# A change to a kernel

A Trainium2 kernel in raw Bass. Each change is traced through the code before it is run; then its result is given, and at the end why.

## The inputs

From the reference program:

~~~python
kernel_name = 'mk_prb_d2_jaxref_r8_b79b87'
~~~

The reference program's inputs, by name, type and shape:

~~~text
L0_attn_x: float32 [2, 2048, 256]
L0_attn_norm1_w: float32 [256]
L0_attn_wq: float32 [256, 128]
L0_attn_wk: float32 [256, 128]
L0_attn_wv: float32 [256, 256]
L0_attn_gk_w1: float32 [256, 16]
L0_attn_gk_w2: float32 [16, 128]
L0_attn_gk_b: float32 [128]
L0_attn_wg: float32 [256, 256]
L0_attn_gnorm_w: float32 [32]
L0_attn_wo: float32 [256, 256]
L0_attn_ffn_norm_w: float32 [256]
L0_attn_w_gate: float32 [256, 704]
L0_attn_w_up: float32 [256, 704]
L0_attn_w_down: float32 [704, 256]
L0_ffn_gate_w: float32 [14, 256]
L0_ffn_cls_w: float32 [14, 256]
L0_ffn_extra_scale: float32 [14]
L0_ffn_extra_bias: float32 [14]
L0_ffn_wg: float32 [14, 176, 256]
L0_ffn_wu: float32 [14, 176, 256]
L0_ffn_wd: float32 [14, 256, 176]
L0_ffn_sg: float32 [352, 256]
L0_ffn_su: float32 [352, 256]
L0_ffn_sd: float32 [256, 352]
L1_attn_norm_w: float32 [256]
L1_attn_in_proj_w: float32 [6448, 256]
L1_attn_conv_w: float32 [3072, 4]
L1_attn_conv_b: float32 [3072]
L1_attn_dt_bias: float32 [48]
L1_attn_A_log: float32 [48]
L1_attn_D_param: float32 [48]
L1_attn_inner_norm_w: float32 [3072]
L1_attn_out_proj_w: float32 [256, 3072]
L1_attn_conv_state: float32 [1, 3072, 3]
L1_attn_ssm_state: float32 [1, 48, 128, 64]
L1_ffn_router_w: float32 [256, 16]
L1_ffn_gate_w: float32 [16, 256, 96]
L1_ffn_up_w: float32 [16, 256, 96]
L1_ffn_down_w: float32 [16, 96, 256]
~~~

## The kernel

This version passes the check below. Parts that the changes do not touch are left out, as marked.

~~~python
from contextlib import ExitStack
import concourse.bass as bass
from concourse import mybir
F32 = mybir.dt.float32
F32R = mybir.dt.float32r
U32 = mybir.dt.uint32
I32 = mybir.dt.int32
ACT = mybir.ActivationFunctionType
ALU = mybir.AluOpType
AX = mybir.AxisListType
P = 128
B, T, D = 2, 2048, 256
KD = D // P
TS = 512
NS = T // TS
NJ = TS // P
# ... lines 17 to 25 left out
NCT = DI // P
NR = 4
MLP_W = 2 * KD * P + D
MP_IN, MP_OUT = 2 * KD * P, D
MP_VEC = MP_IN + MP_OUT
MP_CS = MP_VEC + 8
# ... lines 32 to 43 left out
def mm3(pe, out, w, x, first=True, last=True):
# ... lines 45 to 48 left out
class Phase:
# ... lines 50 to 55 left out
    def clear(self):
        first = self.pool[0].num
# ... lines 58 to 63 left out
    act.activation(out, x, ACT.Ln, bias=eps).then_inc(ph[name + "_ln"], 1)
    need(act, ph, **{name + "_ln": 1})
    act.activation(out, out, ACT.Exp, scale=-0.5).then_inc(ph[name], 1)
def program(nc, xT, table, gla_w, gla_wo, wbc, moe0, ffn0, moe1, mamba, a_dram, outT):
    ctx = ExitStack()
    with ctx:
        pool = [ctx.enter_context(nc.semaphore(f"sig{i}")) for i in range(118)]
        assert [s.num for s in pool] == list(range(pool[0].num, pool[0].num + len(pool)))
        def sb(name, shape, dt=F32, where=ctx):
            return where.enter_context(nc.sbuf_tensor(name, shape, dt))
        bank = ctx.enter_context(nc.psum_tensor("bank", [P, 8, TS], F32))
        tab = sb("tab", [P, TABLE_W])
        def col(name):
            a, b = _cols[name]
            return tab[:, a:b]
# ... lines 79 to 91 left out
        ea_drams = tuple(nc.dram_tensor(f"ea_scratch{b}", (HM, T), F32, kind="Internal").ap() for b in range(B))
# ... lines 93 to 123 left out
def places(dve, p, n0, E, NG, one, pick, comb, ranks, sums, tmp, past, numbers, count, found, base, out):
# ... lines 125 to 132 left out
    blocks, upto_b, first, starts, parts = (count[:, i] for i in range(5))
# ... lines 134 to 178 left out
def layer0(nc, pool, bank, xT, gla_w, gla_wo, ffn0, m_dram, ffn_dram, wi_dram, wo_dram, acc_dram, moe0, rows_dram,
           sorted_dram, disp, swdge, col, colk):
    G = B * NS
# ... lines 182 to 185 left out
    MLP, RF = MLP_W, 3
    with ExitStack() as own:
        def sb(name, shape, dt=F32):
            return own.enter_context(nc.sbuf_tensor("l0_" + name, shape, dt))
        w_hi, w_lo = sb("gw_hi", [P, KD, 768], F32R), sb("gw_lo", [P, KD, 768], F32R)
        wo_hi, wo_lo = sb("gwo_hi", [P, KD, D], F32R), sb("gwo_lo", [P, KD, D], F32R)
        state = sb("state", [P, 2, D])
# ... lines 193 to 195 left out
        ph = Phase(nc, pool)
# ... lines 197 to 241 left out
        x_tok = xo[:].rearrange("p k t -> p (k t)").rearrange("p (j d) -> p j d", d=D)
# ... lines 243 to 248 left out
        s_raw, s_out = sb("s_raw", [P, MP_CS]), sb("s_out", [P, 2 * MLP], F32R)
        ph = Phase(nc, pool)
# ... lines 251 to 253 left out
        def done(eng, name, g, per=1):
            if g >= 0:
                eng.wait_ge(ph[name], (g + 1) * per)
        def has(g):
            return 0 <= g < G
# ... lines 259 to 277 left out
        BEATS = range(-1, G + 2)
        with nc.Block(no_gpsimd_drain=True) as block:
            @block.sync
            def _(sp):
# ... lines 282 to 317 left out
                for k in BEATS:
                    a, c, f = k, k - 1, k - 2
                    fetch(split_of(k, 0))
                    if has(k - 3):
                        bb, ts = at(k - 3)
# ... lines 323 to 331 left out
                    if has(a + 1) and a >= 0:
                        bb, ts = at(a + 1)
# ... lines 334 to 352 left out
                bb, ts = at(G - 1)
# ... lines 354 to 575 left out
            def _(act):
# ... lines 577 to 600 left out
                def high(n):
# ... lines 602 to 606 left out
                    act.activation(s_out[:, 0:w], s_raw[:, 0:w], ACT.Copy).then_inc(ph["high"], 1)
                def tanh_gate(f, t):
# ... lines 609 to 611 left out
                    act.activation(su[:, n % 2], bank[:, 4, :], ACT.Tanh, scale=0.5).then_inc(ph["th"], 1)
                def hidden_high(f, t):
# ... lines 614 to 616 left out
                    act.activation(u_hi[:, n % 2], su[:, n % 2], ACT.Copy).then_inc(ph["u_hi"], 1)
                def high_part(out, src):
                    return act.activation(out, src, ACT.Copy)
                for k in BEATS:
                    a, c, f = k, k - 1, k - 2
                    if has(a):
# ... lines 623 to 625 left out
                        act.activation(lowrank, bank[0:LR, 4, :], ACT.Copy).then_inc(ph["rank"], 1)
# ... lines 627 to 629 left out
                        act.activation(rt["gate"][:], lg[:, :, E0:2 * E0], ACT.Tanh, scale=0.5).then_inc(ph["rgate"], 1)
                    high(split_of(k, 0))
                    if has(a):
# ... lines 633 to 636 left out
                        act.activation(g_l[:], bank[:, 4, :], ACT.Abs, bias=col("gk_b")).then_inc(ph["absz"], 1)
                        done(act, "absz", a)
                        act.activation(g_l[:], g_l[:], ACT.Exp, scale=-1.0).then_inc(ph["e1"], 1)
                        done(act, "xt", a)
                        done(act, "yms", a - 2)
                        act.activation(xo[:].rearrange("p k t -> p (k t)"),
                                       bank[:, 4:6, :].rearrange("p j d -> p (j d)"), ACT.Copy).then_inc(ph["x_tok"], 1)
                        done(act, "v_ps", a)
                        done(act, "o_ps", (a - 2) * NC0 + NC0 - 1)
                        act.activation(v[:, a % 2].rearrange("p j d -> p (j d)"),
                                       bank[:, 4:6, :].rearrange("p j d -> p (j d)"), ACT.Copy).then_inc(ph["v"], 1)
# ... lines 648 to 653 left out
                    if has(a):
                        done(act, "gate_ps", a)
                        done(act, "og", a - 2)
                        act.activation(sgate[:, a % 2], bank[:, 4:6, :], ACT.Tanh, scale=0.5).then_inc(ph["tgate"], 1)
                    if has(f):
                        tanh_gate(f, 0)
                    if has(c):
                        done(act, "hms", c)
                        act.activation(hs[:], bank[:, 6:8, :], ACT.Ln, bias=col("eps6")).then_inc(ph["hr_ln"], 1)
                    if has(a):
                        done(act, "e1", a)
                        act.activation(g_l[:], g_l[:], ACT.Ln, bias=1.0).then_inc(ph["l1"], 1)
                    if has(c):
                        exp_of(hs[:], "hr", c)
                    if has(a):
# ... lines 669 to 671 left out
                        act.activation(eb[:], cum[:], ACT.Exp, scale=1.0 / GNORM).then_inc(ph["eb"], 1)
# ... lines 673 to 680 left out
                    if has(a):
                        done(act, "ke", a - 1)
                        act.activation(enb[:], cum[:], ACT.Exp, scale=-1.0 / GNORM).then_inc(ph["enb"], 1)
                        done(act, "rest", a)
                        act.activation(rest[:], rest[:], ACT.Exp, scale=1.0 / GNORM).then_inc(ph["el"], 1)
# ... lines 686 to 721 left out
            def _(pl):
                def masked(c, n):
# ... lines 724 to 726 left out
                    pl.tensor_tensor(qb[:, n % 4], qe[:, n * CH:(n + 1) * CH].unsqueeze(1).broadcast_to([P, H0, CH]),
                                     col("headmask").unsqueeze(2).broadcast_to([P, H0, CH]), ALU.mult).then_inc(ph["qb"], 1)
# ... lines 729 to 745 left out
                def low(n):
# ... lines 747 to 752 left out
                    pl.tensor_tensor(s_out[:, w:2 * w], s_raw[:, 0:w], s_out[:, 0:w].bitcast(F32), ALU.subtract).then_inc(ph["low"], 1)
# ... lines 754 to 783 left out
            def _(dve):
                def advance(c, n):
# ... lines 786 to 788 left out
                    if n == NC0 - 1 and c % NS == NS - 1:
                        dve.memset(state[:, (n + 1) % 2], 0.0).then_inc(ph["state"], 1)
                    else:
                        dve.scalar_tensor_tensor(state[:, (n + 1) % 2], state[:, n % 2],
                                                 eb[:, (n + 1) * CH - 1:(n + 1) * CH], um[:, n % 2],
                                                 ALU.mult, ALU.add).then_inc(ph["state"], 1)
                def core(c, j):
# ... lines 796 to 799 left out
                    dve.tensor_tensor(am[:], bank[:, 6, :].rearrange("p (h c) -> p h c", h=H0),
                                      col("causal64").unsqueeze(1).broadcast_to([P, H0, CH]), ALU.mult).then_inc(ph["am"], 1)
# ... lines 802 to 833 left out
                def wide(t):
                    return t.broadcast_to([P, NJ, E0])
# ... lines 836 to 851 left out
                def choose(a):
# ... lines 853 to 860 left out
                    dve.tensor_tensor(rt["bi"][:, :, 0:E0], rt["pr"][:, :, 0:E0],
                                      col("bias0").unsqueeze(1).broadcast_to([P, NJ, E0]), ALU.add).then_inc(ph["biased"], 1)
                    dve.tensor_tensor(rt["sh"][:, :, 0:E0], rt["pr"][:, :, 0:E0],
                                      col("scale0").unsqueeze(1).broadcast_to([P, NJ, E0]), ALU.mult).then_inc(ph["scaled"], 1)
# ... lines 865 to 873 left out
                    io = col("iota")[:, 0:E0].unsqueeze(1).broadcast_to([P, NJ, E0])
                    js = slice(a * NJ, (a + 1) * NJ)
# ... lines 876 to 906 left out
                def decay_sum(a):
# ... lines 908 to 917 left out
                    dve.tensor_tensor(rest[:].rearrange("p (c t) -> p c t", c=NC0),
                                      c3[:, :, CH - 1:CH].broadcast_to([P, NC0, CH]), c3, ALU.subtract).then_inc(ph["rest"], 1)
                def out_norm(c):
                    done(dve, "hr", c)
                    done(dve, "yms", c - 1)
# ... lines 923 to 955 left out
                def attention_sum(c):
# ... lines 957 to 960 left out
                    dve.tensor_tensor(base[:, c % 3], bank[:, 0:2, :], base[:, c % 3], ALU.add).then_inc(ph["acc"], 1)
# ... lines 962 to 964 left out
                def scale_out(n):
                    if n is None or n < NT - 1:
                        return
                    if n == NT - 1:
                        done(dve, "low", n - 1)
                        dve.memset(s_raw[:], 0.0).then_inc(ph["s_zero"], 1)
# ... lines 971 to 977 stand in the diff
                    scale_out(split_of(k, 0))
                    if has(c):
                        core(c, 1)
# ... lines 981 to 1025 left out
                    if has(f):
                        done(dve, "down", f * NT + NT - 1)
                        dve.tensor_tensor(base[:, f % 3], bank[:, 6:8, :], base[:, f % 3], ALU.add).then_inc(ph["evac"], 1)
# ... lines 1029 to 1037 left out
def experts(nc, pool, bank, moe0, sorted_dram, out_dram, disp, col):
# ... lines 1039 to 1041 left out
    with ExitStack() as own:
        def sb(name, shape, dt=F32, where=own):
            return where.enter_context(nc.sbuf_tensor("ex_" + name, shape, dt))
        gu_hi, gu_lo = sb("gu_hi", [P, E0, KD, GU], F32R), sb("gu_lo", [P, E0, KD, GU], F32R)
        wd_hi, wd_lo = sb("wd_hi", [HH, E0, 2, D], F32R), sb("wd_lo", [HH, E0, 2, D], F32R)
        RG = 4
        with ExitStack() as setup:
            raw = sb("raw", [P, RG, 2 * KD * P], F32, setup)
# ... lines 1050 to 1053 left out
            def tile_of(i, k):
                return raw[:, i % RG, 2 * k * P:2 * (k + 1) * P].rearrange("p (m c) -> p m c", m=2)[:, :, 0:E0 * Q]\
                    .rearrange("p m (e f) -> p m e f", e=E0)
            with nc.Block(no_gpsimd_drain=True) as block:
                @block.sync
                def _(sp):
                    for i in range(NI):
                        if i >= RG:
                            sp.wait_ge(ph["low"], 2 * (i - RG + 1))
                        sp.dma_start(raw[:, i % RG, :], moe0[i, :, 0:2 * KD * P]).then_inc(ph[f"raw{i % RG}"], 16)
# ... lines 1064 to 1068 left out
                def _(act):
                    for i in range(NI):
                        act.wait_ge(ph[f"raw{i % RG}"], (i // RG + 1) * 16)
                        for k in range(KD):
                            act.activation(columns(gu_hi, i, k), tile_of(i, k), ACT.Copy).then_inc(ph["high"], 1)
                        if i % NI2 == NI2 - 1:
                            h = i // NI2
                            act.wait_ge(ph[f"down{h}"], NI2 * 16)
                            act.activation(wd_hi[:, :, h, :], wd_raw[:, :, h, :], ACT.Copy).then_inc(ph["down_high"], 1)
# ... lines 1078 to 1089 left out
        with ExitStack() as blocks:
# ... lines 1091 to 1096 left out
            XT, UG, HT, OUT = 0, 2, 4, 6
            ph = Phase(nc, pool)
            def done(eng, name, n):
                if n >= 0:
                    eng.wait_ge(ph[name], n + 1)
            def has(n):
                return 0 <= n < NB
            def rows(n):
                return slice(n * P, (n + 1) * P)
            BEATS = range(-2, NB + 3)
            with nc.Block(no_gpsimd_drain=True) as block:
# ... lines 1108 to 1125 left out
                def _(pe):
                    expert = {}
                    def turn(n):
                        pe.wait_ge(ph[f"x{n % RX}"], (n // RX + 1) * 16)
                        done(pe, "x_lo", n - 2)
                        for k in range(KD):
                            i = pe.transpose(bank[:, XT + n % 2, k * P:(k + 1) * P], x[:, n % RX, k * P:(k + 1) * P], col("ident"))
# ... lines 1133 to 1178 left out
                def _(act):
# ... lines 1180 to 1184 left out
                    def tanh(n):
                        done(act, "gu", n)
                        done(act, "gated", n - 2)
                        act.activation(th[:, n % 2], bank[:, UG + n % 2, 0:IN0], ACT.Tanh, scale=0.5).then_inc(ph["th"], 1)
# ... lines 1189 to 1193 left out
                    def out(n):
# ... lines 1195 to 1197 left out
                        act.activation(y[:, n % RO], bank[:, OUT + n % 2, 0:D], ACT.Copy).then_inc(ph["y"], 1)
# ... lines 1199 to 1233 left out
def front(nc, pool, bank, wbc, acc_dram, rows_out, sorted_dram, f_dram, a_drams, ea_drams, dec_dram, disp, disp1, swdge,
          st, x_all, col, colk):
    G = B * NS
    NG = NS * NJ
    with ExitStack() as own:
        def sb(name, shape, dt=F32):
            return own.enter_context(nc.sbuf_tensor("fr_" + name, shape, dt))
# ... lines 1241 to 1243 left out
        ph = Phase(nc, pool)
        with nc.sbuf_tensor("fr_bc_raw", [P, KD, D], F32) as w_raw, nc.Block(no_gpsimd_drain=True) as block:
            @block.sync
            def _(sp):
                sp.dma_start(w_raw[:], wbc).then_inc(ph["raw"], 16)
                sp.wait_ge(ph["raw"], 16)
# ... lines 1250 to 1263 left out
        RA = 3
        acc = sb("acc", [P, RA, KD, TS])
# ... lines 1266 to 1279 left out
        ph = Phase(nc, pool)
        def done(eng, name, g, per=1):
            if g >= 0:
                eng.wait_ge(ph[name], (g + 1) * per)
        def has(g):
            return 0 <= g < G
# ... lines 1286 to 1295 left out
        BEATS = range(G + 2)
        SCATTER = {NS + 2: (0, 5), NS + 3: (5, 10), NS + 4: (10, NG)}
        with nc.Block(no_gpsimd_drain=True) as block:
            @block.sync
            def _(sp):
                def fetch(g):
                    bb, ts = at(g)
                    if g >= RA:
                        sp.wait_ge(ph[f"kept{g % RA}"], g // RA * 16)
                    sp.dma_start(acc[:, g % RA], acc_dram[bb, :, :, ts]).then_inc(ph[f"acc{g % RA}"], 16)
                fetch(0)
                n = sorted_dram.shape[0] // 4
                for i in range(4):
                    sp.dma_start(sorted_dram[i * n:(i + 1) * n].rearrange("(p r) d -> p r d", p=P),
                                 zeros[:].unsqueeze(1).broadcast_to([P, n // P, D])).then_inc(ph["cleared"], 16)
                for k in BEATS:
# ... lines 1312 to 1314 left out
                    if has(c):
                        bb, ts = at(c)
                        done(sp, "base", c)
                        sp.dma_start(acc_dram[bb, :, :, ts], acc[:, c % RA]).then_inc(ph[f"kept{c % RA}"], 16)
# ... lines 1319 to 1322 left out
                        sp.dma_start(a_drams[bb][:, ts], a_log).then_inc(ph["a_out"], 16)
                        sp.dma_start(ea_drams[bb][:, ts], absz).then_inc(ph["a_out"], 16)
# ... lines 1325 to 1526 left out
            def _(dve):
                for k in BEATS:
# ... lines 1529 to 1591 left out
                    if has(c):
# ... lines 1593 to 1602 left out
                        dve.tensor_tensor(dt, lnu, d, ALU.add).then_inc(ph["sp"], 1)
# ... lines 1604 to 1622 left out
                        dve.tensor_tensor(rest.rearrange("p (j t) -> p j t", j=NJ),
                                          a3[:, :, P - 1:P].broadcast_to([HM, NJ, P]), a3, ALU.subtract).then_inc(ph["rest"], 1)
                        done(dve, "cb_ps", c)
                        dve.tensor_tensor(st["cb"][:, js, :], bank[:, 4, :].rearrange("p (j t) -> p j t", j=NJ),
                                          col("causal128").unsqueeze(1).broadcast_to([P, NJ, P]), ALU.mult).then_inc(ph["cb"], 1)
# ... lines 1628 to 1640 left out
def experts1(nc, pool, bank, moe1, sorted_dram, rows_out, acc_dram, disp1, swdge, x_all, col):
    G = B * NS
    NI = moe1.shape[0]
    GU, HH, Q = 2 * IN1, IN1, 8
    N = B * NB1
    NG = NS * NJ
    with ExitStack() as own:
        def sb(name, shape, dt=F32, where=own):
            return where.enter_context(nc.sbuf_tensor("ey_" + name, shape, dt))
        gu_hi, gu_lo = sb("gu_hi", [P, NE, KD, GU], F32R), sb("gu_lo", [P, NE, KD, GU], F32R)
        wd_hi, wd_lo = sb("wd_hi", [HH, NE, D], F32R), sb("wd_lo", [HH, NE, D], F32R)
        RG = 4
        with ExitStack() as setup:
            raw = sb("raw", [P, RG, 2 * KD * P], F32, setup)
# ... lines 1655 to 1660 left out
            with nc.Block(no_gpsimd_drain=True) as block:
                @block.sync
                def _(sp):
                    for i in range(NI):
                        if i >= RG:
                            sp.wait_ge(ph["low"], 2 * (i - RG + 1))
                        sp.dma_start(raw[:, i % RG, :], moe1[i, :, 0:2 * KD * P]).then_inc(ph[f"raw{i % RG}"], 16)
# ... lines 1668 to 1670 left out
                def _(act):
                    for i in range(NI):
                        act.wait_ge(ph[f"raw{i % RG}"], (i // RG + 1) * 16)
                        for k in range(KD):
                            act.activation(columns(gu_hi, i, k), tile_of(i, k), ACT.Copy).then_inc(ph["high"], 1)
                    act.wait_ge(ph["down"], NI * 16)
                    act.activation(wd_hi[:], wd_raw[:], ACT.Copy).then_inc(ph["down_high"], 1)
# ... lines 1678 to 1693 left out
        acc = sb("acc", [P, 2, KD, TS])
        ring = x_all[:, 0:4 * NJ, :].rearrange("p (a j c) d -> p a j c d", a=2, c=2)
        z = x_all[:, 4 * NJ:5 * NJ, :]
        IN, UG, HT, OUT, SUM = 0, 2, 4, 5, 6
        ph = Phase(nc, pool)
        def done(eng, name, n, per=1):
            if n >= 0:
                eng.wait_ge(ph[name], (n + 1) * per)
        def has(n):
            return 0 <= n < N
# ... lines 1704 to 1708 left out
        BEATS = range(-2, N + 3)
# ... lines 1710 to 1712 left out
        with nc.Block(no_gpsimd_drain=True) as block:
            @block.sync
            def _(sp):
                def fetch(g):
                    bb, ts = at(g)
                    if g >= 2:
                        sp.wait_ge(ph[f"kept{g % 2}"], g // 2 * 16)
                    sp.dma_start(acc[:, g % 2], acc_dram[bb, :, :, ts]).then_inc(ph[f"acc{g % 2}"], 16)
                def keep(g):
                    bb, ts = at(g)
                    done(sp, "sum", g)
                    sp.dma_start(acc_dram[bb, :, :, ts], acc[:, g % 2]).then_inc(ph[f"kept{g % 2}"], 16)
# ... lines 1725 to 1749 left out
            def _(pe):
# ... lines 1751 to 1773 left out
                def down(n):
# ... lines 1775 to 1777 left out
                    o = bank[:, OUT, 0:D]
# ... lines 1779 to 1783 left out
                def rows_turned(g):
                    done(pe, "sum", g - 1)
# ... lines 1786 to 1790 left out
                for k in BEATS:
# ... lines 1792 to 1809 left out
            def _(act):
                def high(n):
                    done(act, "xt", n)
                    done(act, "gu", n - 2)
                    act.activation(x_hi[:, n % 2].rearrange("p k t -> p (k t)"), bank[:, IN + n % 2, 0:D], ACT.Copy)\
                        .then_inc(ph["x_hi"], 1)
                def tanh(n):
                    done(act, "gu", n)
                    done(act, "gated", n - 2)
                    act.activation(th[:, n % 2], bank[:, UG + n % 2, 0:HH], ACT.Tanh, scale=0.5).then_inc(ph["th"], 1)
                def hidden_high(n):
                    done(act, "ht", n)
                    done(act, "out", n - 2)
                    act.activation(h_hi[:, n % 2], bank[0:HH, HT, 0:P], ACT.Copy, scale=0.5).then_inc(ph["h_hi"], 1)
                def out(n):
# ... lines 1825 to 1827 left out
                    act.activation(y[:, n % RO], bank[:, OUT, 0:D], ACT.Copy).then_inc(ph["y"], 1)
                def first(g):
                    done(act, "turned", g - 1)
                    for j in range(NJ):
                        n = g * NJ + j
                        act.wait_ge(swdge[f"back{g % 2}{j}"], (g // 2 + 1) * 32)
                        act.activation(z[:, j], ring[:, g % 2, j, 0, :], ACT.Copy, scale=disp1["weight"][:, 0, n:n + 1])\
                            .then_inc(ph["first"], 1)
                for k in BEATS:
# ... lines 1837 to 1844 left out
                    if slice_of(k) is not None:
                        first(slice_of(k))
                for g in range(NS, G):
                    first(g)
# ... lines 1849 to 1869 left out
            def _(dve):
# ... lines 1871 to 1885 left out
                def second(g):
                    for j in range(NJ):
                        n = g * NJ + j
                        done(dve, "first", n)
                        dve.scalar_tensor_tensor(z[:, j], ring[:, g % 2, j, 1, :], disp1["weight"][:, 1, n:n + 1], z[:, j],
                                                 ALU.mult, ALU.add).then_inc(ph["z"], 1)
                def add(g):
                    dve.wait_ge(ph[f"acc{g % 2}"], (g // 2 + 1) * 16)
                    done(dve, "turned", g)
                    dve.tensor_tensor(acc[:, g % 2], bank[:, SUM:SUM + KD, :], acc[:, g % 2], ALU.add).then_inc(ph["sum"], 1)
                for k in BEATS:
# ... lines 1897 to 1918 left out
def ssm(nc, pool, bank, m_dram, wi_dram, wo_dram, a_drams, ea_drams, dec_dram, acc_dram, f_dram, outT, st, col):
    with ExitStack() as own:
        def sb(name, shape, dt=F32):
            return own.enter_context(nc.sbuf_tensor(name, shape, dt))
        b_tok, c_feat, cb, a_tok, w_tok = (st[n] for n in ("b_tok", "c_feat", "cb", "a_tok", "w_tok"))
        G = B * NS
        N, R, HALF = G * NCT, 3, NCT // 2
        wi = sb("wi", [P, R, 2 * MP_IN], F32R)
        wo = sb("wo", [P, R, MP_OUT])
        a_wide = sb("a_wide", [P, R, 2, TS])
        ea = sb("ea", [P, R, TS])
# ... lines 1930 to 1936 stand in the diff
        cv, tz = sb("cv", [P, TS]), sb("tz", [P, TS])
        xs = sb("xs", [P, 2, TS])
        zs = sb("zs", [P, NS, TS])
        x_tok, xd = sb("x_tok", [P, NJ, P]), sb("xd", [P, NJ, P])
        mt, mm = sb("mt", [P, 2, TS]), sb("mm", [P, 2, TS])
# ... lines 1942 to 1948 stand in the diff
        X, Z, XT, INTRA, INTER, UPD, OUT = 1, 0, 2, 3, 4, 5, 6
        ph = Phase(nc, pool)
        def done(eng, name, g, per=1):
            if g >= 0:
                eng.wait_ge(ph[name], (g + 1) * per)
        def landed(eng, name, g, per=16):
            eng.wait_ge(ph[f"{name}{g % R}"], (g // R + 1) * per)
        def has(g):
            return 0 <= g < N
        def step(s):
            return slice(s % NS * TS, (s % NS + 1) * TS)
        def chunk(j):
# ... lines 1961 to 1967 stand in the diff
            def _(sp):
                def weights_in(g):
                    done(sp, "zp", g - R)
# ... lines 1971 to 1976 left out
                def since_start(g):
                    done(sp, "t1", g - R)
                    t, s = g % NCT, g // NCT
                    for h in range(2):
                        src = ea_drams[s // NS][2 * t + h:2 * t + h + 1, step(s)].rearrange("o t -> (o t)")
                        sp.dma_start(ea[h * PH:(h + 1) * PH, g % R], src.partition_broadcast(PH)).then_inc(ph[f"ea{g % R}"], 16)
# ... lines 1983 to 1989 left out
                def decays(s):
                    done(sp, "state", (s - 1) * NCT - 1, NJ)
                    sp.dma_start(dec[:, s % 2], dec_dram[s * HM * NJ:(s + 1) * HM * NJ].partition_broadcast(P))                        .then_inc(ph[f"dec{s % 2}"], 16)
                def sums(s):
# ... lines 1994 to 2000 stand in the diff
                    done(sp, "inter", (NS - 1) * NCT - 1)
                    sp.dma_start(chain[:, 0], m_dram[:, :, MP_ST:MP_W].rearrange("t p c -> p t c")).then_inc(ph["init"], 16)
                inputs(0)
                weights_in(0)
                sp.dma_start(vec[:], m_dram[:, :, MP_VEC:MP_ST].rearrange("t p c -> p t c")).then_inc(ph["vec"], 16)
# ... lines 2006 to 2008 left out
                for k in range(-1, N + 1):
# ... lines 2010 to 2014 left out
                    if has(k - 1):
                        weights_out(k - 1)
                    s, t = k // NCT, k % NCT
# ... lines 2018 to 2026 stand in the diff
                keep(G - 1)
                done(sp, "kept", G - 1, 16)
            @block.tensor
            def _(pe):
                def project(g, dst, m, name):
# ... lines 2032 to 2034 left out
                    for k in range(KD):
                        a = (2 * k + m) * P
                        i = mm3(pe, bank[:, dst, :], (wi[:, g % R, a:a + P], wi[:, g % R, MP_IN + a:MP_IN + a + P]),
                                (f[:, s % 2, 0, k, :], f[:, s % 2, 1, k, :]), k == 0, k == KD - 1)
                    i.then_inc(ph[name], 1)
                def scores(g):
                    done(pe, "mm", g)
                    done(pe, "x_tok", g)
                    done(pe, "t2", g - 1)
                    for j in range(NJ):
                        for h in range(2):
                            i = pe.matmul(bank[h * PH:(h + 1) * PH, INTRA, chunk(j)], x_tok[:, j, h * PH:(h + 1) * PH],
                                          mm[:, h, chunk(j)], start=True, stop=True)
                    i.then_inc(ph["intra"], 1)
# ... lines 2049 to 2054 stand in the diff
                    i.then_inc(ph["u"], 1)
                def from_state(g):
                    done(pe, "state", g, NJ)
                    done(pe, "t1", g - 1)
                    for j in range(NJ):
                        a = g // NCT * TS + j * P
                        i = pe.matmul(bank[:, INTER, chunk(j)], before(g, j), c_feat[:, a:a + P], start=True, stop=True)
                    i.then_inc(ph["inter"], 1)
                def project_out(g):
                    t, s = g % NCT, g // NCT
# ... lines 2065 to 2086 stand in the diff
                for k in BEATS:
                    if has(k):
# ... lines 2089 to 2094 stand in the diff
                        scores(k - 1)
                        update(k - 1)
                    if k - 2 in (0, NS * NCT):
# ... lines 2098 to 2106 stand in the diff
                        turn(k)
            @block.scalar
            def _(act):
                def convolve(g):
                    s, t = g // NCT, g % NCT
                    done(act, "xp", g)
                    act.wait_ge(ph["edge"], 2 * s + (t >= HALF) + 1)
                    if s < G - 1:
                        act.activation(halo[:, t, :], bank[:, X, TS - 3:TS], ACT.Copy).then_inc(ph["halo"], 1)
                    done(act, "xs", g - 1)
                    act.activation(cv[:], bank[:, X, :], ACT.Identity, bias=taps[:, t, 4:5], scale=taps[:, t, 3:4])\
                        .then_inc(ph["c0"], 1)
                def gate(g):
                    done(act, "zp", g)
                    done(act, "zs", g - 1)
                    act.activation(tz[:], bank[:, Z, :], ACT.Tanh, scale=0.5).then_inc(ph["tz"], 1)
                def differences(g, h):
# ... lines 2124 to 2127 left out
                    for j in range(NJ):
                        i = act.activation(mt[:, h, chunk(j)], a_wide[:, g % R, h, chunk(j)], ACT.Relu,
                                           bias=a_tok[:, s * NJ + j, 2 * t + h:2 * t + h + 1], scale=-1.0)
                    if h:
                        i.then_inc(ph["arg"], 1)
                def tanh(g):
                    done(act, "tap", g, NR)
                    done(act, "x_tok", g - 1)
                    act.activation(bank[:, XT, :], cv[:], ACT.Tanh).then_inc(ph["th"], 1)
                def square(g):
                    done(act, "y", g)
                    done(act, "y2", g - 1)
                    act.activation(ys[:], y[:], ACT.Square).then_inc(ph["ys"], 1)
                def decays(g):
                    done(act, "arg", g)
                    act.activation(mt[:], mt[:], ACT.Exp, scale=-1.0).then_inc(ph["ex"], 1)
                def tokens(g):
                    done(act, "xt", g)
# ... lines 2146 to 2163 stand in the diff
                    if has(k - 3):
# ... lines 2165 to 2174 stand in the diff
            def _(pl):
                def decayed(g):
                    s = g // NCT
                    done(pl, "ex", g)
                    done(pl, "intra", g - 1)
                    pl.tensor_tensor(mm[:], mt[:], cb[:, s * NJ:(s + 1) * NJ, :].rearrange("p j t -> p (j t)")
                                     .unsqueeze(1).broadcast_to([P, 2, TS]), ALU.mult).then_inc(ph["mm"], 1)
                def to_end(g):
                    s, t = g // NCT, g % NCT
                    done(pl, "x_tok", g)
                    done(pl, "u", g - 1)
                    pl.tensor_tensor(xd[:].rearrange("p j (h c) -> p j h c", h=2),
                                     x_tok[:].rearrange("p j (h c) -> p j h c", h=2),
                                     w_tok[:, s * NJ:(s + 1) * NJ, 2 * t:2 * t + 2].unsqueeze(3)
                                     .broadcast_to([P, NJ, 2, PH]), ALU.mult).then_inc(ph["xd"], 1)
                def outputs(g):
                    done(pl, "t2", g)
                    done(pl, "t1", g)
                    done(pl, "ys", g - 1)
# ... lines 2194 to 2197 left out
                    done(pl, "out", g - 2)
                    pl.tensor_tensor(yz[:, g % 2], y[:], zs[:, g % NS], ALU.mult).then_inc(ph["yz"], 1)
                def squares(g):
                    s, t = g // NCT, g % NCT
# ... lines 2202 to 2211 stand in the diff
                        to_end(k - 1)
                    if has(k - 3):
                        outputs(k - 3)
# ... lines 2215 to 2242 stand in the diff
                        a = NR - 1 - k
                        dve.scalar_tensor_tensor(cv[:, a:TS], bank[:, X, 0:TS - a], taps[:, t, k:k + 1], cv[:, a:TS],
                                                 ALU.mult, ALU.add).then_inc(ph["tap"], 1)
                def gate(g):
# ... lines 2247 to 2249 left out
                def silu(g):
                    done(dve, "th", g)
                    done(dve, "t2", g - 2)
                    dve.scalar_tensor_tensor(xs[:, g % 2], bank[:, XT, :], 1.0, cv[:], ALU.add, ALU.mult).then_inc(ph["xs"], 1)
                def scan(g):
# ... lines 2255 to 2259 left out
                    if g >= NCT:
                        done(dve, "state", g - NCT, NJ)
                    if g == NS * NCT:
                        dve.wait_ge(ph["init"], 32)
                    for j in range(NJ):
                        if j:
                            dve.wait_ge(ph["state"], g * NJ + j)
                        after = part[:, g % 2, j, :] if j < NJ - 1 else chain[:, (s + 1) % 2, t, :]
                        if j == NJ - 1 and s % NS == NS - 1:
                            dve.sem_inc(ph["state"], 1)
                            break
                        for h in range(2):
                            hs = slice(h * PH, (h + 1) * PH)
                            d = (2 * t + h) * NJ + j
                            i = dve.scalar_tensor_tensor(after[:, hs], before(g, j)[:, hs], dec[:, s % 2, d:d + 1],
                                                         bank[:, UPD, j * P + h * PH:j * P + (h + 1) * PH], ALU.mult, ALU.add)
                        i.then_inc(ph["state"], 1)
                def own_tokens(g):
                    done(dve, "intra", g)
                    done(dve, "y", g - 2)
                    dve.scalar_tensor_tensor(t2[:, g % 2], xs[:, g % 2], vec[:, g % NCT, 5:6], bank[:, INTRA, :],
                                             ALU.mult, ALU.add).then_inc(ph["t2"], 1)
                def state_part(g):
                    done(dve, "inter", g)
# ... lines 2284 to 2322 stand in the diff
    import concourse.bacc as bacc
    from concourse.bass_utils import run_bass_kernel_spmd as run
    w = {n: np.asarray(a) for n, a in inputs.items()}
# ... lines 2326 to 2339 left out
    put("mean_di", np.full((P, P), 1.0 / DI))
    put("scan64", np.broadcast_to(f % CH != 0, (P, TS)))
    put("scan128", np.broadcast_to(f % P != 0, (P, TS)))
# ... lines 2343 to 2346 left out
    put("iota", np.broadcast_to(f[:, :NE], (P, NE)))
    put("bias0", np.broadcast_to(w["L0_ffn_extra_bias"], (P, E0)))
    put("scale0", np.broadcast_to(w["L0_ffn_extra_scale"], (P, E0)))
# ... lines 2350 to 2353 left out
    put("eps5", np.full((P, 1), 1e-5))
# ... lines 2355 to 2406 left out
~~~

## The check

Each version is built for the chip and then run in the instruction-level simulator with its race detector on. The run must end, and the outputs must be finite and agree with the reference within bounds. A version can fail by a data race, a semaphore race, a deadlock, NaN or inf, wrong values, a read of memory that it has not written, or a refusal by the build. The simulator fills memory that was never written with NaN and refuses most reads of bytes that still belong to an earlier tile.

## Change 1, to the kernel above

~~~diff
--- before.py
+++ after.py
@@ -971,7 +971,7 @@
                         return
                     split_in(dve, n)
                     split_kept(dve, n - 1)
-                    dve.tensor_scalar(s_out[:, 2 * MP_IN:2 * MP_IN + MP_OUT], s_raw[:, MP_IN:MP_VEC],
+                    dve.tensor_scalar(s_out[:, 2 * MP_IN:2 * MP_IN + MP_OUT].bitcast(F32), s_raw[:, MP_IN:MP_VEC],
                                       s_raw[:, MP_VEC + 6:MP_VEC + 7], 0.5, ALU.mult, ALU.mult).then_inc(ph["s_wo"], 1)
                 for k in BEATS:
                     a, c, f = k, k - 1, k - 2
@@ -1930,7 +1930,7 @@
         dec = sb("dec", [P, 2, HM * NJ])
         vec = sb("vec", [P, NCT, 12])
         taps = sb("taps", [P, NCT, 5])
-        halo, edge = sb("halo", [P, NCT, 3]), sb("edge", [P, NCT, 3])
+        halo, first = sb("halo", [P, NCT, 3]), sb("edge", [P, NCT, 3])
         edge1, edge2 = sb("edge1", [P, NCT, 2]), sb("edge2", [P, NCT, 1])
         chain = sb("chain", [P, 2, NCT, P])
         part = sb("part", [P, 2, NJ - 1, P])
@@ -1942,7 +1942,8 @@
         t1, t2 = sb("t1", [P, TS]), sb("t2", [P, 2, TS])
         y, ys = sb("y", [P, TS]), sb("ys", [P, TS])
         yz = sb("yz", [P, 2, TS])
-        y2, yr = sb("y2", [P, TS]), sb("yr", [P, TS])
+        y2, yr = sb("y2", [P, 2, TS]), sb("yr", [P, TS])
+        PIECE = TS // 2
         proj = sb("proj", [P, KD, TS])
         f = sb("f", [P, 2, 2, KD, TS], F32R)
         acc = sb("acc", [P, KD, TS])
@@ -1961,7 +1962,7 @@
             return slice(j * P, (j + 1) * P)
         def before(g, j):
             return part[:, g % 2, j - 1, :] if j else chain[:, (g // NCT) % 2, g % NCT, :]
-        BEATS = range(N + 6)
+        BEATS = range(N + 7)
         LAST = NCT - 1
         with nc.Block(no_gpsimd_drain=True) as block:
             @block.sync
@@ -1994,7 +1995,7 @@
                     done(sp, "kept", s - 1, 16)
                     sp.dma_start(acc[:], acc_dram[s // NS, :, :, step(s)]).then_inc(ph["acc"], 16)
                 def keep(s):
-                    done(sp, "sum", s)
+                    done(sp, "sum", s, 4)
                     sp.dma_start(outT[s // NS, :, :, step(s)], acc[:]).then_inc(ph["kept"], 16)
                 def start():
                     done(sp, "state", (NS - 1) * NCT - 1, NJ)
@@ -2018,9 +2019,9 @@
                     if t == 4 and s + 1 < G:
                         inputs(s + 1)
                         decays(s + 1)
-                    if t == 8 and 0 < s:
+                    if t == 15 and 0 < s:
                         keep(s - 1)
-                    if t == 8 and has(k):
+                    if t == 15 and has(k):
                         sums(s)
                     if k == (NS - 1) * NCT + 4:
                         start()
@@ -2049,6 +2050,8 @@
                 def update(g):
                     done(pe, "xd", g)
                     done(pe, "state", g - 1, NJ)
+                    if g % NCT >= 4:
+                        done(pe, "yr_ln", g // NCT - 1)
                     for j in range(NJ):
                         i = pe.matmul(bank[:, UPD, chunk(j)], b_tok[:, g // NCT * NJ + j, :], xd[:, j, :],
                                       start=True, stop=True)
@@ -2065,22 +2068,20 @@
                     done(pe, "yz", g)
                     landed(pe, "wo", g)
                     if t == 0:
-                        done(pe, "evac", s - 1)
+                        done(pe, "raw", s - 1)
                     for m in range(KD):
                         i = pe.matmul(bank[:, OUT + m, :], wo[:, g % R, m * P:(m + 1) * P], yz[:, g % 2],
                                       start=t == 0, stop=t == LAST)
                     i.then_inc(ph["out"], 1)
                 def mean_square(s):
+                    g = min(s * NCT + LAST + 3, N - 1)
                     done(pe, "y2", s * NCT + LAST)
-                    done(pe, "x_tok", min(s * NCT + LAST + 3, N - 1))
-                    done(pe, "xs", min(s * NCT + LAST + 4, N - 1))
-                    pe.matmul(bank[:, XT, :], col("mean_di"), y2[:], start=True, stop=True).then_inc(ph["yms"], 1)
+                    done(pe, "u", g)
+                    done(pe, "state", g, NJ)
+                    pe.matmul(bank[:, UPD, :], col("mean_di"), y2[:, s % 2], start=True, stop=True).then_inc(ph["yms"], 1)
                 def turn(g):
                     done(pe, "xs", g)
                     done(pe, "x_tok", g - 1)
-                    s, t = g // NCT, g % NCT
-                    if t >= 3:
-                        done(pe, "yr_ln", s - 1)
                     for j in range(NJ):
                         i = pe.transpose(bank[:, XT, chunk(j)], xs[:, g % 2, chunk(j)], col("ident"))
                     i.then_inc(ph["xt"], 1)
@@ -2089,6 +2090,10 @@
                         landed(pe, "wi", k)
                         done(pe, "tap", k - 1, NR)
                         project(k, X, 1, "xp")
+                    e = k - 5
+                    if has(e) and e % NCT == LAST:
+                        mean_square(e // NCT)
+                    if has(k):
                         done(pe, "zs", k - 1)
                         project(k, Z, 0, "zp")
                     if has(k - 1):
@@ -2098,9 +2103,6 @@
                         pe.wait_ge(ph["init"], 16 * (k // (NS * NCT) + 1))
                     if has(k - 2):
                         from_state(k - 2)
-                    e = k - 4
-                    if has(e) and e % NCT == LAST:
-                        mean_square(e // NCT)
                     if has(k - 4):
                         project_out(k - 4)
                     if has(k):
@@ -2146,18 +2148,28 @@
                     done(act, "intra", g - 1)
                     done(act, "xd", g - 1)
                     act.activation(x_tok[:].rearrange("p j c -> p (j c)"), bank[:, XT, :], ACT.Copy).then_inc(ph["x_tok"], 1)
+                def evacuate(s):
+                    done(act, "out", s * NCT + LAST)
+                    done(act, "sum", s - 1, 4)
+                    act.activation(proj[:], bank[:, OUT:OUT + KD, :], ACT.Copy).then_inc(ph["raw"], 1)
                 def inverse_norm(s):
                     done(act, "yms", s)
-                    done(act, "evac", s - 1)
-                    act.activation(yr[:], bank[:, XT, :], ACT.Ln, bias=col("eps5")).then_inc(ph["yr_ln"], 1)
+                    done(act, "evac", s - 1, 4)
+                    act.activation(yr[:], bank[:, UPD, :], ACT.Ln, bias=col("eps5")).then_inc(ph["yr_ln"], 1)
                     done(act, "yr_ln", s)
                     act.activation(yr[:], yr[:], ACT.Exp, scale=-0.5).then_inc(ph["yr"], 1)
                 act.wait_ge(ph["vec"], 16)
                 act.activation(taps[:], vec[:, :, 0:5], ACT.Copy, scale=0.5).then_inc(ph["taps"], 1)
                 act.wait_ge(ph["taps"], 1)
                 for k in BEATS:
+                    e = k - 5
+                    if has(e) and e % NCT == LAST:
+                        evacuate(e // NCT)
                     if has(k):
                         convolve(k)
+                    if has(e) and e % NCT == LAST:
+                        inverse_norm(e // NCT)
+                    if has(k):
                         gate(k)
                         differences(k, 0)
                         tanh(k)
@@ -2165,10 +2177,6 @@
                         square(k - 3)
                     if has(k):
                         differences(k, 1)
-                    e = k - 4
-                    if has(e) and e % NCT == LAST:
-                        inverse_norm(e // NCT)
-                    if has(k):
                         decays(k)
                         tokens(k)
             @block.gpsimd
@@ -2202,10 +2210,10 @@
                     done(pl, "ys", g)
                     done(pl, "y2", g - 1)
                     if t == 0:
-                        done(pl, "yms", s - 1)
-                        pl.tensor_copy(y2[:], ys[:]).then_inc(ph["y2"], 1)
+                        done(pl, "yms", s - 2)
+                        pl.tensor_copy(y2[:, s % 2], ys[:]).then_inc(ph["y2"], 1)
                     else:
-                        pl.tensor_tensor(y2[:], y2[:], ys[:], ALU.add).then_inc(ph["y2"], 1)
+                        pl.tensor_tensor(y2[:, s % 2], y2[:, s % 2], ys[:], ALU.add).then_inc(ph["y2"], 1)
                 for k in BEATS:
                     if has(k - 1):
                         decayed(k - 1)
@@ -2215,28 +2223,28 @@
                         squares(k - 3)
             @block.vector
             def _(dve):
-                def edges(s, half):
+                def edge(s, half, i):
                     ts = slice(half * HALF, (half + 1) * HALF)
                     n = 5 * (2 * s + half)
                     src = halo[:, ts, :] if s % NS else vec[:, ts, 8:11]
-                    if s % NS:
-                        done(dve, "halo", (s - 1) * NCT + half * HALF + HALF - 1)
                     def tap(k, width):
                         return taps[:, ts, k:k + 1].broadcast_to([P, HALF, width])
-                    dve.tensor_tensor(edge[:, ts, :], src, tap(0, 3), ALU.mult).then_inc(ph["edge_op"], 1)
-                    dve.tensor_tensor(edge1[:, ts, :], src[:, :, 1:3], tap(1, 2), ALU.mult).then_inc(ph["edge_op"], 1)
-                    dve.tensor_tensor(edge2[:, ts, :], src[:, :, 2:3], tap(2, 1), ALU.mult).then_inc(ph["edge_op"], 1)
-                    dve.wait_ge(ph["edge_op"], n + 3)
-                    dve.tensor_tensor(edge[:, ts, 0:2], edge[:, ts, 0:2], edge1[:, ts, :], ALU.add).then_inc(ph["edge_op"], 1)
-                    dve.wait_ge(ph["edge_op"], n + 4)
-                    i = dve.tensor_tensor(edge[:, ts, 0:1], edge[:, ts, 0:1], edge2[:, ts, :], ALU.add)
-                    i.then_inc(ph["edge_op"], 1)
-                    dve.wait_ge(ph["edge_op"], n + 5)
-                    dve.sem_inc(ph["edge"], 1)
+                    if i == 0 and s % NS:
+                        done(dve, "halo", (s - 1) * NCT + half * HALF + HALF - 1)
+                    if i < 3:
+                        o = (first, edge1, edge2)[i]
+                        dve.tensor_tensor(o[:, ts, :], src[:, :, i:3], tap(i, 3 - i), ALU.mult).then_inc(ph["edge_op"], 1)
+                    if i == 3:
+                        dve.wait_ge(ph["edge_op"], n + 3)
+                        dve.tensor_tensor(first[:, ts, 0:2], first[:, ts, 0:2], edge1[:, ts, :], ALU.add).then_inc(ph["edge_op"], 1)
+                    if i == 4:
+                        dve.wait_ge(ph["edge_op"], n + 4)
+                        dve.tensor_tensor(first[:, ts, 0:1], first[:, ts, 0:1], edge2[:, ts, :], ALU.add).then_inc(ph["edge"], 1)
+                        dve.sem_inc(ph["edge_op"], 1)
                 def convolve(g):
                     t = g % NCT
                     done(dve, "c0", g)
-                    dve.tensor_tensor(cv[:, 0:3], cv[:, 0:3], edge[:, t, :], ALU.add).then_inc(ph["tap"], 1)
+                    dve.tensor_tensor(cv[:, 0:3], cv[:, 0:3], first[:, t, :], ALU.add).then_inc(ph["tap"], 1)
                     for k in range(NR - 1):
                         if k:
                             dve.wait_ge(ph["tap"], g * NR + k + 1)
@@ -2284,39 +2292,41 @@
                     landed(dve, "ea", g, 32)
                     done(dve, "y", g - 1)
                     dve.tensor_tensor(t1[:], bank[:, INTER, :], ea[:, g % R], ALU.mult).then_inc(ph["t1"], 1)
-                def evacuate(s):
-                    done(dve, "out", s * NCT + LAST)
+                def scale(s, i):
+                    m, ts = i // 2, slice(i % 2 * PIECE, (i % 2 + 1) * PIECE)
+                    done(dve, "raw", s)
                     done(dve, "yr", s)
-                    dve.tensor_tensor(proj[:], bank[:, OUT:OUT + KD, :], yr[:].unsqueeze(1).broadcast_to([P, KD, TS]), ALU.mult)\
-                        .then_inc(ph["evac"], 1)
-                def add(s):
-                    done(dve, "evac", s)
+                    dve.tensor_tensor(proj[:, m, ts], proj[:, m, ts], yr[:, ts], ALU.mult).then_inc(ph["evac"], 1)
+                def add(s, i):
+                    m, ts = i // 2, slice(i % 2 * PIECE, (i % 2 + 1) * PIECE)
+                    dve.wait_ge(ph["evac"], 4 * s + i + 1)
                     done(dve, "acc", s, 16)
-                    dve.tensor_tensor(acc[:], acc[:], proj[:], ALU.add).then_inc(ph["sum"], 1)
+                    dve.tensor_tensor(acc[:, m, ts], acc[:, m, ts], proj[:, m, ts], ALU.add).then_inc(ph["sum"], 1)
                 dve.wait_ge(ph["taps"], 1)
-                edges(0, 0)
-                edges(0, 1)
+                for i in range(10):
+                    edge(0, i // 5, i % 5)
                 dve.wait_ge(ph["init"], 16)
                 for k in BEATS:
-                    e = k - 5
-                    if has(e) and e % NCT == LAST:
-                        evacuate(e // NCT)
                     if has(k):
                         convolve(k)
                         gate(k)
                         silu(k)
                     s, t = k // NCT, k % NCT
-                    if t == HALF + 1 and s + 1 < G:
-                        edges(s + 1, 0)
-                    if t == 1 and 0 < s < G:
-                        edges(s, 1)
+                    if 0 <= t - HALF - 1 < 5 and s + 1 < G:
+                        edge(s + 1, 0, t - HALF - 1)
+                    if 0 <= t - 1 < 5 and 0 < s < G:
+                        edge(s, 1, t - 1)
                     if has(k - 1):
                         scan(k - 1)
                         own_tokens(k - 1)
                     if has(k - 2):
                         state_part(k - 2)
-                    if has(e) and e % NCT == LAST:
-                        add(e // NCT)
+                    if s and 6 <= t < 14 and s < G:
+                        (add if t % 2 else scale)(s - 1, (t - 6) // 2)
+                for i in range(4):
+                    scale(G - 1, i)
+                for i in range(4):
+                    add(G - 1, i)
         ph.clear()
 def kernel(**inputs):
     import numpy as np
~~~

### Trace

1. Hunks in order.
- Layer0 `scale_out`: the output `s_out` slice is viewed as F32.
- ssm tiles: `edge` is renamed `first`; `y2` becomes [P, 2, TS]; `PIECE` = 256; `BEATS` is now N + 7.
- sp: `keep` waits `sum` at 4 per slice; `keep` and `sums` move from t == 8 to t == 15.
- pe: `update` gets a `yr_ln` wait for t >= 4; `project_out` waits `raw` in place of `evac`; `mean_square` writes bank UPD (5) in place of XT (2), at e = k - 5, between the X and Z projections; `turn` loses its `yr_ln` wait.
- act: new `evacuate` (banks 6 and 7 to `proj`, semaphore `raw`); `inverse_norm` reads UPD and runs after `convolve(k)`.
- pl: `y2` is indexed by s % 2 and waits `yms` of s - 2.
- dve: edge work is split into single ops, as are scale and add (four pieces each); `evacuate` is removed.

2. Layer0 view. `s_out` is F32R and the slice is written as F32, also 4 bytes wide. The ssm reads it through `wo`, an F32 tile. The widths agree, so the bitcast is legal.

3. Size. `y2` grows by 2048 bytes per partition. The widths of `tab` and `st` are left out, so no total can be formed.

4. Value of NCT. Its DI is left out. `t == 4` and `t == 8` are used in the old loop and `t == 15` in the new one, which fits NCT = 16, HALF = 8, N = 128. At k = -1, t = 15 too, but s = -1 fails `0 < s` and `has(k)`. No stray DMA is issued.

5. Edges. Are the counts right? `edge(0, i // 5, i % 5)` brings `edge` to 2 and `edge_op` to 10. At s = 0, t = 9..13 it issues (1, 0, 0..4) with n = 10: waits 13 and 14, then `edge` = 3. At s = 1, t = 1..5 it issues (1, 1, ..) with n = 15, `edge` = 4. ACT at slice 1 needs 3 for t = 0 and 4 for t = 8. The last tensor op carries the `edge` increment itself, so it fires on completion. The `sem_inc` of `edge_op` may run before that op finishes, yet it only lifts n + 4 to n + 5, and the next wait also needs three later tensor ops. `convolve` on DVE reads `first` after `c0`, which ACT issues after its `edge` wait. Overwriting `halo` on ACT also sits behind that `edge` wait. Shapes: `o` is 3 - i wide, `src[:, :, i:3]` the same. Sound.

6. Scale and add. For slice 1, t = 6, 8, 10, 12 scale pieces 0..3 of slice 0 and t = 7, 9, 11, 13 add them. The add waits `evac` at 4s + i + 1, exactly that piece. `sum` reaches 4 at t = 13, and sp keeps at t = 15. Slice 7 is handled after the loop by four scales and four adds, after which `keep(G - 1)` sees 32. The `acc` load of slice s waits `kept` of s - 1. No circular wait shows.

7. `proj` reuse. `evacuate(s)` waits `sum` of s - 1 at 4, so `proj` was fully read. `project_out` at t = 0 waits `raw` of the prior slice before banks 6 and 7 are restarted. At k = 20, ACT evacuates slice 0, needing `out` 16, which PE issued at beat 19. This closes.

8. `y2` halves. Slice 2 writes half 0 again after `yms` of slice 0, and the mean-square matmul that read it completes at that count. Closed by `done(pl, "yms", s - 2)`.

9. Bank UPD before the mean square. At k = 20, e = 15, so `mean_square(0)` runs with g = min(18, 127) = 18. It waits `u` at 19 and `state` at 19 * 4 = 76. `update(18)` was issued in beat 19, and `scan(18)` on DVE runs in beat 19. So the previous UPD contents are consumed before the overwrite. The entry to the bank is ordered.

10. Bank UPD after the mean square. Which update is next on PE? The same beat, k = 20, goes on: Z projection, `scores(19)`, `update(19)`. In `update`, g = 19 and g % 16 = 3. The guard is `if g % NCT >= 4:`, so `done(pe, "yr_ln", g // NCT - 1)` is skipped. The first guarded update is g = 20, in beat 21. `update(19)` writes `bank[:, UPD, chunk(j)]` for j = 0..3, the whole 512 columns that `mean_square(0)` has just written and that ACT must read with `act.activation(yr[:], bank[:, UPD, :], ACT.Ln, ...)`.

11. Does some other wait order ACT's Ln before `update(19)`? ACT runs that Ln in its beat 20, after `evacuate(0)` and `convolve(20)`. The printed PE waits between the two matmuls are:
- `zs` of 19: made by DVE in beat 19.
- `mm` of 19: Pool, from `ex` 19, which is ACT beat 19, and `intra` 18.
- `x_tok` of 19: ACT beat 19.
- `t2` of 18: DVE beat 19.
- `xd` of 19: Pool, from `x_tok` 19 and `u` 18.
- `state` of 18: DVE beat 19.

None of them depends on an ACT instruction at or after the Ln of beat 20. The wait on `raw` of slice 0 is in `project_out(16)`, later in beat 20, and `raw` precedes the Ln anyway. Lines 2032 to 2034 of `project` are left out; the printed part gives them no role with `yr_ln`.

12. Effect. ACT's Ln waits `yms`, PE does not wait for it, so the PE write of `update(19)` and the ACT read of bank 5 are unordered, on all four quadrants. The Trainium skill's PSUM page says that a TensorE write and a ScalarE read on one bank and quadrant at once is a collision, and that such accesses are to be semaphore-guarded by bank. If the update lands first, `yr` also gets the logarithm of wrong numbers. The same gap recurs for s = 1..6 at k = 36, 52 and so on. For s = 7, k = 132 and `has(k - 1)` is false.

13. XT. With `mean_square` gone from bank 2, `turn` needs no `yr_ln` wait; its `xs` and `x_tok` waits remain.

14. Weighing. Edges, pieces, the `y2` ring and the kept sums are ordered. The one open pair is `update(16s + 19)` against the Ln in `inverse_norm(s)`: the guard starts one update too late. No happens-before path exists on any schedule, so the race detector should report it at beat 20, ahead of any value comparison. The forecast is a data race on PSUM bank 5. What remains uncertain is a wait hidden in the left-out lines.

Verdict before the run: it fails with a data race (chance of passing: 5 in 100).

### Result

The version failed with a data race.

~~~text
PsumBankConflict: PSUM bank conflict (core 0): PE WRITE(bank) and the earlier Activation READ(bank) both use PSUM bank 5, partitions 0-31, and nothing orders them: the earlier instruction is Activation instruction #1831 and engine PE is only synchronized with Activation instructions through #1827.
Prior Instruction I-37961 : ACT Activation wait:S[sig40]>=1 out=[dt.float32@yr_set:[[512, 128], [1, 512]]] in=[dt.float32@bank_set+2560:[[4096, 128], [1, 512]], dt.float32@tab_set+2043:[[2392, 128], [1, 1]], 1, 0] func=ActivationFunctionType.Ln  update:S[sig42]++1
Current Instruction I-29047 :  PE Matmult wait:S[sig23]>=108 out=[dt.float32@bank_set+2560:[[4096, 128], [1, 128]]] in=[dt.float32@xd_set:[[512, 128], [1, 128]], dt.float32@b_tok_set+512:[[4096, 128], [1, 128]]] start_tensor_calc=True stop_tensor_calc=True tile_size=(128, 128) tile_position=(0, 0) 
~~~

## Trying a fix

Step 10 found it, with NCT misjudged. PE's b_tok+512 means slice 1 and its state wait 108 = 4 * 27, so NCT = 24: unguarded `update(27)` against ACT's Ln (`yms` >= 1). The guard must start at remainder 3, since `mean_square` shares that beat.

~~~diff
--- before.py
+++ after.py
@@ -2051,5 +2051,5 @@
                     done(pe, "xd", g)
                     done(pe, "state", g - 1, NJ)
-                    if g % NCT >= 4:
+                    if g % NCT >= 3:
                         done(pe, "yr_ln", g // NCT - 1)
                     for j in range(NJ):
~~~

The update after each mean square now waits for the Ln that reads bank 5; DVE's next scan follows through `u`. No circle shows: before that Ln, ACT needs `out`, `xp` and `yms`, all issued earlier on PE, plus `xs`, `edge` and old `sum` and `evac` counts. Later updates keep their wait, and the last slice has none after it. No space or count changes. What remains is a second fault hidden behind the first, in left-out lines or the split pieces. Chance of passing: 88 in 100.

The patched version passed the check.

The run confirms that the guard at 3 orders the reported pair and that no deadlock or later fault was hidden; the patched version was not run on a chip. Reading the 108 as `state` is an inference, which the printed `b_tok` offset fits. The patch cures the fault. No other printed place needs the same mending, and the other hunks were not tested alone.

## Why change 1 failed

The rule that decides is the checker's, and the Trainium skill's PSUM page agrees: a TensorE write and a ScalarE read of one bank and quadrant must be ordered by a semaphore. Before the change the Ln read XT, and the `yr_ln` wait in `turn`, from `t >= 3`, protected it. A chip would be harmed if the two overlap (collision, wrong read data) or if the update lands first (wrong `yr`); not run.

The trace in hindsight. The forecast was right; steps 10 and 11 decided it: the first update after the mean square has remainder 3 and no `yr_ln` wait.

Step 4, "fits NCT = 16, HALF = 8, N = 128", was a guess on a left-out DI. The message implies 24, 12 and 192; "At k = -1, t = 15 too" is then t = 23.

The numbers built on it are false too:
- step 5, "t = 9..13": 13..17; "4 for t = 8": t = 12
- step 7, "At k = 20": 28; "`out` 16": 24; "beat 19": 27
- step 9, "k = 20, e = 15": 28, 23; "g = min(18, 127) = 18": min(26, 191) = 26; "`u` at 19": 27; "`state` at 19 * 4 = 76": 27 * 4 = 108; "`update(18)`" and "`scan(18)`" in "beat 19": 26, in beat 27
- step 10, "g = 19": 27, in beat 28; "g % 16": g % 24; the first guarded update, "g = 20, in beat 21": 28, in beat 29
- step 11, the indices 19 and 18: 27 and 26; beats 19 and 20: 27 and 28; "`project_out(16)`": `project_out(24)`
- step 12, "`update(19)`": `update(27)`; "k = 36, 52": 52, 76; "k = 132": 196
- step 14, "`update(16s + 19)`": `update(24s + 27)`; "beat 20": 28

The failing run settles the doubt about a hidden wait: none orders the pair.

To carry over. When a PSUM result moves to another bank, then to rule out a bank conflict with its read, find the first later access to that bank on each engine other than the reader's, in issue order, and check that a wait orders it after the read. Where the wait stands under a threshold, the threshold must include that access; an index offset between the old and the new place can shift it.
